# A change to a kernel

A Trainium2 kernel in Tile for eight cores. Each change is traced through the code before it is run; then its result is given, and at the end why.

## The inputs

From the reference program:

~~~python
kernel_name = 'mk_adaln_d1_jaxref_r8_e9f245'
_drawn_inputs = setup_float32
def setup_float32(seed: int=0):
    np.random.seed(seed)
    _w = jnp.asarray
    def _L0_attn_setup():
        import jax, jax.numpy as jnp
        import numpy as np
        B, T, D, H = (2, 256, 128, 16)
        DH = D // H
        key = jax.random.key(0)
        k1, k2, k3 = jax.random.split(key, 3)
        x = jax.random.normal(k1, (B, T, D), dtype=jnp.float32)
        Wqkv = jax.random.normal(k2, (D, 3 * D), dtype=jnp.float32) * (1.0 / np.sqrt(D))
        Wproj = jax.random.normal(k3, (D, D), dtype=jnp.float32) * (1.0 / np.sqrt(D))
        return {'x': x, 'Wqkv': Wqkv, 'Wproj': Wproj}
    _L0_attn_in = _L0_attn_setup()
    def _L0_ffn_setup():
        import jax, jax.numpy as jnp
        import numpy as np
        B, T, D, DFF, E = (4, 256, 128, 512, 8)
        key = jax.random.key(0)
        ks = jax.random.split(key, 4)
        s_in = 1.0 / np.sqrt(D)
        s_ff = 1.0 / np.sqrt(DFF)
        return {'x': jax.random.normal(ks[0], (B, T, D), dtype=jnp.float32), 'gate_W': jax.random.normal(ks[1], (D, E), dtype=jnp.float32) * s_in, 'gate_b': jnp.zeros((E,), dtype=jnp.float32), 'W1': jax.random.normal(ks[2], (E, D, DFF), dtype=jnp.float32) * s_in, 'b1': jnp.zeros((E, DFF), dtype=jnp.float32), 'W2': jax.random.normal(ks[3], (E, DFF, D), dtype=jnp.float32) * s_ff, 'b2': jnp.zeros((E, D), dtype=jnp.float32)}
    _L0_ffn_in = _L0_ffn_setup()
    _L0_c = _w((lambda *s: np.random.randn(*s).astype(np.float32) * 0.05)(16, 128))
    _L0_wmod = _w((lambda *s: np.random.randn(*s).astype(np.float32) * 0.05)(128, 6 * 128) * 128 ** (-0.5))
    _d = {'L0_attn_x': _L0_attn_in['x'], 'L0_attn_Wqkv': _L0_attn_in['Wqkv'], 'L0_attn_Wproj': _L0_attn_in['Wproj'], 'L0_ffn_gate_W': _L0_ffn_in['gate_W'], 'L0_ffn_gate_b': _L0_ffn_in['gate_b'], 'L0_ffn_W1': _L0_ffn_in['W1'], 'L0_ffn_b1': _L0_ffn_in['b1'], 'L0_ffn_W2': _L0_ffn_in['W2'], 'L0_ffn_b2': _L0_ffn_in['b2'], 'L0_c': _L0_c, 'L0_wmod': _L0_wmod}
    _x0 = _d['L0_attn_x']
    _d['L0_attn_x'] = jax.random.normal(jax.random.fold_in(jax.random.key(0), 1), (16, 512, 128), dtype=_x0.dtype)
    del _x0
    return _d
def setup_float32(seed=0):
    import zlib
    import numpy as np
    out = dict(_drawn_inputs(seed))
    spreads = {'L0_ffn_gate_b': (0.0, 0.1), 'L0_ffn_b1': (0.0, 0.483), 'L0_ffn_b2': (0.0, 0.333)}
    factors = {}
    for name, (base, spread) in spreads.items():
        noise = np.random.default_rng([zlib.crc32(name.encode()), seed]).standard_normal(out[name].shape)
        drawn = base * np.exp(spread * noise) if base else spread * noise
        out[name] = jnp.asarray(drawn.astype(out[name].dtype))
    for name, factor in factors.items():
        out[name] = (out[name] * factor).astype(out[name].dtype)
    return out
def setup_inputs():
    return {k: jnp.asarray(v).astype(jnp.bfloat16) for k, v in setup_float32(0).items()}
~~~

## The kernel

This version passes the check below.

~~~python
import contextlib
from concourse import mybir
import concourse.bass as bass
F32 = mybir.dt.float32
F16 = mybir.dt.float16
BF = mybir.dt.bfloat16
I32 = mybir.dt.int32
U32 = mybir.dt.uint32
AF = mybir.ActivationFunctionType
ALU = mybir.AluOpType
AX = mybir.AxisListType
ET = mybir.EngineType
SCALE = 1.0 / 8.0 ** 0.5
LIMIT = 80.0
CAPS = {"A": 128, "B": 96, "C": 64}
TILES = {"A": [(0, 0, 0), (0, 0, 1), (0, 1, 0), (0, 1, 1)], "B": [(1, 0, 0), (1, 0, 1), (1, 1, 0)], "C": [(1, 1, 1)]}
BATCH = {"A": 0, "B": 1, "C": 1}
PAIRED = {(0, 1): True, (1, 0): True, (0, 0): False, (1, 1): False}
LAG = 3
WARM = 900
def input_shard_spec():
    ax = ("core_a", "core_b", "hbm")
    return {"L0_attn_x": (ax, None, None), "L0_c": (ax, None)}
def kernel(tc, ins, outs):
    nc = tc.nc
    x, out = ins["L0_attn_x"], outs[0]
    PE, ACT, DVE, POOL, SP = nc.tensor, nc.scalar, nc.vector, nc.gpsimd, nc.sync
    with contextlib.ExitStack() as es:
        es.enter_context(tc.manual_schedule(engines={ET.PE, ET.Activation, ET.DVE, ET.Pool, ET.SP}))
        cp = es.enter_context(tc.sbuf_pool(name="const", bufs=1))
        wk = es.enter_context(tc.sbuf_pool(name="work", bufs=2))
        ps = es.enter_context(tc.psum_pool(name="ps", bufs=1))
        tags = ["m0", "m1", "m2"]
        def bank(lane, shape, dtype, name):
            return ps.tile(shape, dtype, name=name, tag=tags[lane], bufs=1)
        cols = [0.0]
        def mm(o, lhsT, rhs, start, stop):
            PE.matmul(o, lhsT=lhsT, rhs=rhs, start=start, stop=stop, skip_group_check=True)
            n = 1
            for d in rhs.shape[1:]:
                n *= d
            cols[0] += n * rhs.shape[0] / 128
        def tr(o, i, idn):
            PE.transpose(o, i, idn)
            cols[0] += 128
        x_sb = cp.tile([128, 4, 2, 128], BF, name="x_sb")
        cT = cp.tile([128, 2], BF, name="cT")
        wmod = cp.tile([128, 768], BF, name="wmod")
        wqkv = cp.tile([128, 384], BF, name="wqkv")
        wproj = cp.tile([128, 128], BF, name="wproj")
        gw = cp.tile([128, 8], BF, name="gw")
        gbr = cp.tile([1, 8], BF, name="gbr")
        b1p = cp.tile([64, 128], BF, name="b1p")
        b2r = cp.tile([64, 512], BF, name="b2r")
        b2c = cp.tile([2, 512], BF, name="b2c")
        w1 = cp.tile([128, 8, 512], BF, name="w1")
        w2 = cp.tile([128, 8, 4, 128], BF, name="w2")
        ident = cp.tile([128, 128], BF, name="ident")
        zer = cp.tile([128, 512], BF, name="zer")
        eps = cp.tile([128, 1], F32, name="eps")
        nhalf = cp.tile([128, 4], F32, name="nhalf")
        iota8 = cp.tile([128, 8], F32, name="iota8")
        iotaS = cp.tile([128, 1024], F16, name="iotaS")
        piota = {}
        for ch in "ABC":
            piota[ch] = cp.tile([128, 8], F32, name="piota" + ch)
        ones = cp.tile([128, 128], BF, name="ones")
        tri = cp.tile([128, 128], BF, name="tri")
        blk = cp.tile([128, 128], BF, name="blk")
        sel2 = cp.tile([2, 128], BF, name="sel2")
        pidx = cp.tile([128, 1], I32, name="pidx")
        hm = cp.tile([128, 8, 128], BF, name="hm")
        qm = cp.tile([128, 2, 4, 8, 128], BF, name="qm")
        kT = cp.tile([128, 2, 512], BF, name="kT")
        va = cp.tile([128, 2, 4, 16, 9], BF, name="va")
        outt = {ch: cp.tile([128, len(TILES[ch]), 128], BF, name="out" + ch) for ch in "ABC"}
        every = {ch: cp.tile([128, 8, len(TILES[ch]) * 128], BF, name="every" + ch) for ch in "ABC"}
        fl = cp.tile([128, 9], F32, name="fl")
        fbf = cp.tile([128, 16], BF, name="fbf")
        fev = cp.tile([128, 8, 16], BF, name="fev")
        obank = ps.tile([128, 2, 256], F32, name="obank", tag="o", bufs=1)
        def xload(b, g, s=None):
            if PAIRED[b, g]:
                SP.dma_start(out=x_sb[:, 2 * b + g], in_=x[b, 256 * g:256 * g + 256].rearrange("(p s) d -> p s d", s=2))
            elif s is None:
                SP.dma_start(out=x_sb[:, 2 * b + g], in_=x[b, 256 * g:256 * g + 256].rearrange("(s p) d -> p s d", s=2))
            else:
                SP.dma_start(out=x_sb[:, 2 * b + g, s], in_=x[b, 256 * g + 128 * s:256 * g + 128 * s + 128])
        with nc.allow_non_contiguous_dma("tiny transposed load of c"):
            ACT.dma_start(out=cT[:], in_=ins["L0_c"].rearrange("b d -> d b"))
        xload(0, 0, 0)
        ACT.dma_start(out=wmod[:], in_=ins["L0_wmod"][:, :])
        ACT.preload_act_table_set("natural_log_exp_and_others")
        xload(0, 0, 1)
        SP.dma_start(out=wqkv[:], in_=ins["L0_attn_Wqkv"][:, :])
        xload(0, 1)
        SP.dma_start(out=wproj[:], in_=ins["L0_attn_Wproj"][:, :])
        xload(1, 0)
        xload(1, 1)
        SP.dma_start(out=gw[:], in_=ins["L0_ffn_gate_W"][:, :])
        SP.dma_start(out=gbr[:], in_=ins["L0_ffn_gate_b"][None, :])
        for k in range(2):
            SP.dma_start(out=b1p[32 * k:32 * k + 32, :], in_=ins["L0_ffn_b1"].rearrange("e (c f) -> (e c) f", c=4))
            SP.dma_start(out=b2r[32 * k:32 * k + 1, :], in_=ins["L0_ffn_b2"][4 * k:4 * k + 4, :].rearrange("e d -> (e d)")[None, :])
        SP.dma_start(out=b2c[:].rearrange("p (j d) -> p j d", j=4), in_=ins["L0_ffn_b2"].rearrange("(j p) d -> p j d", p=2))
        SP.dma_start(out=w1[:], in_=ins["L0_ffn_W1"].rearrange("e d f -> d e f"))
        SP.dma_start(out=w2[:], in_=ins["L0_ffn_W2"].rearrange("e (c p) d -> p e c d", p=128))
        DVE.memset(zer[:], 0.0)
        DVE.memset(eps[:], 1e-5)
        POOL.memset(ident[:], 1.0)
        POOL.affine_select(ident[:], ident[:], pattern=[[-1, 128]], compare_op=ALU.is_equal, fill=0.0, base=0, channel_multiplier=1)
        POOL.iota(pidx[:], pattern=[[0, 1]], base=0, channel_multiplier=1)
        pv = cp.tile([128, 1], I32, name="pv")
        DVE.tensor_scalar(pv[:], pidx[:], 3, 7, op0=ALU.logical_shift_right, op1=ALU.bitwise_and)
        pvf = cp.tile([128, 1], F32, name="pvf")
        DVE.tensor_copy(pvf[:], pv[:])
        hmask = cp.tile([128, 8], F32, name="hmask")
        for v in range(8):
            DVE.tensor_scalar(hmask[:, v:v + 1], pvf[:], float(v), None, op0=ALU.is_equal)
        DVE.tensor_copy(hm[:], hmask[:].unsqueeze(2).to_broadcast([128, 8, 128]))
        POOL.memset(va[:, :, :, :, 8:9], 1.0)
        POOL.memset(nhalf[:], -0.5)
        def late_consts():
            POOL.memset(ones[:], 1.0)
            POOL.memset(tri[:], 1.0)
            POOL.affine_select(tri[:], tri[:], pattern=[[1, 128]], compare_op=ALU.is_gt, fill=0.0, base=0, channel_multiplier=-1)
            POOL.memset(blk[:], 1.0)
            bv = blk[:].rearrange("p (h c) -> p h c", c=8)
            POOL.affine_select(bv, bv, pattern=[[-8, 16], [0, 8]], compare_op=ALU.is_ge, fill=0.0, base=0, channel_multiplier=1)
            POOL.affine_select(bv, bv, pattern=[[8, 16], [0, 8]], compare_op=ALU.is_ge, fill=0.0, base=7, channel_multiplier=-1)
            POOL.memset(sel2[:], 1.0)
            POOL.affine_select(sel2[:], sel2[:], pattern=[[1, 128]], compare_op=ALU.is_ge, fill=0.0, base=0, channel_multiplier=-64)
            POOL.affine_select(sel2[:], sel2[:], pattern=[[-1, 128]], compare_op=ALU.is_ge, fill=0.0, base=63, channel_multiplier=64)
            POOL.iota(iota8[:], pattern=[[1, 8]], base=0, channel_multiplier=0, allow_small_or_imprecise_dtypes=True)
            POOL.iota(iotaS[:], pattern=[[1, 1024]], base=0, channel_multiplier=0, allow_small_or_imprecise_dtypes=True)
            for ch, st in (("A", 128), ("B", 96), ("C", 128)):
                POOL.iota(piota[ch][:], pattern=[[st, 8]], base=0, channel_multiplier=1, allow_small_or_imprecise_dtypes=True)
            POOL.memset(fbf[:], 0.0)
        sct = cp.tile([128, 2], F32, name="sct")
        scT = cp.tile([128, 2], BF, name="scT")
        modT = cp.tile([128, 6, 2], F32, name="modT")
        gbf = cp.tile([128, 2, 2], BF, name="gbf")
        wpb = cp.tile([128, 2, 128], BF, name="wpb")
        gbb = cp.tile([128, 2, 128], F32, name="gbb")
        aq = cp.tile([128, 5], F32, name="aq")
        ak = cp.tile([128, 5], F32, name="ak")
        def gates(L):
            gv = modT[:, 2:6:3, :]
            t1 = wk.tile([128, 2, 2], F32, name="gt1")
            t2 = wk.tile([128, 2, 2], F32, name="gt2")
            m = wk.tile([128, 2, 2], F32, name="gm")
            DVE.tensor_scalar_max(t1[:], gv, 0.25)
            DVE.tensor_scalar_min(t2[:], gv, -0.25)
            DVE.tensor_scalar(m[:], gv, 0.0, None, op0=ALU.is_ge)
            DVE.tensor_tensor(t1[:], t1[:], t2[:], op=ALU.subtract)
            DVE.tensor_tensor(t1[:], t1[:], m[:], op=ALU.mult)
            DVE.tensor_tensor(gbf[:], t1[:], t2[:], op=ALU.add)
            yield
            gp = bank(L, [128, 2, 2, 128], F32, "gp")
            for k in range(2):
                for b in range(2):
                    mm(gp[:, k, b], gbf[:, k, b:b + 1].to_broadcast([128, 128]), ident[:], True, True)
            DVE.tensor_tensor(wpb[:], gp[:, 0], wproj[:].unsqueeze(1).to_broadcast([128, 2, 128]), op=ALU.mult)
            DVE.tensor_copy(gbb[:], gp[:, 1])
        def stats(src, n):
            st = wk.tile([128, n, 6], F32, name="st", bufs=4)
            mv = wk.tile([128, n, 2], F32, name="mv", bufs=6)
            for i in range(n):
                DVE.bn_stats(st[:, i], src[:, i])
            for i in range(n):
                DVE.bn_aggr(mv[:, i], st[:, i])
            return mv
        def rstd(mv, n, on_act=False):
            rs = wk.tile([128, n], F32, name="rs", bufs=6)
            if on_act:
                ACT.activation(rs[:], mv[:, :, 1], AF.Ln, bias=eps[:])
                ACT.activation(rs[:], rs[:], AF.Exp, scale=-0.5)
            else:
                POOL.tensor_scalar(rs[:], mv[:, :, 1], 1e-5, None, op0=ALU.add)
                POOL.tensor_tensor(rs[:], rs[:], nhalf[:, 0:n], op=ALU.pow)
            return rs
        def apply_norm(dst, src, mv, rs, n):
            for i in range(n):
                DVE.tensor_scalar(dst[:, i], src[:, i], mv[:, i, 0:1], rs[:, i:i + 1], op0=ALU.subtract, op1=ALU.mult)
        def maxabs(o, i):
            DVE.tensor_reduce(o, i, axis=AX.X, op=ALU.max, apply_absolute_value=True)
        def qkv(L, b, g):
            gi = 2 * b + g
            src = x_sb[:, gi]
            mv = stats(src, 2)
            rs = rstd(mv, 2)
            yield
            yield
            xh = wk.tile([128, 2, 128], BF, name="xh")
            apply_norm(xh, src, mv, rs, 2)
            yield
            tp = bank(L, [128, 2, 128], BF, "tp")
            for s in range(2):
                tr(tp[:, s, :], xh[:, s], ident[:])
            hT = wk.tile([128, 256], BF, name="hT")
            if PAIRED[b, g]:
                DVE.tensor_scalar(hT[:].rearrange("d (p s) -> d p s", s=2), tp[:].rearrange("d s p -> d p s"), modT[:, 1, b:b + 1], modT[:, 0, b:b + 1], op0=ALU.mult, op1=ALU.add)
            else:
                DVE.tensor_scalar(hT[:], tp[:].rearrange("d s p -> d (s p)"), modT[:, 1, b:b + 1], modT[:, 0, b:b + 1], op0=ALU.mult, op1=ALU.add)
            yield
            qp = bank(L, [128, 2, 256], F32, "qp")
            mm(qp[:, 0], wqkv[:, 0:128], hT[:], True, True)
            mm(qp[:, 1], wqkv[:, 128:256], hT[:], True, True)
            qs = wk.tile([128, 256], BF, name="qs")
            DVE.tensor_copy(qs[:], qp[:, 0])
            DVE.tensor_copy(kT[:, b, 256 * g:256 * g + 256], qp[:, 1])
            yield
            vp = bank(L, [128, 2, 128], F32, "vp")
            for j in range(2):
                mm(vp[:, j], hT[:, 128 * j:128 * j + 128], wqkv[:, 256:384], True, True)
            for t in range(2):
                DVE.tensor_tensor(qm[:, b, 2 * g + t], qs[:, 128 * t:128 * t + 128].unsqueeze(1).to_broadcast([128, 8, 128]), hm[:], op=ALU.mult)
                if t == 0:
                    DVE.tensor_copy(va[:, b, 2 * g:2 * g + 2, :, 0:8], vp[:].rearrange("p j (h c) -> p j h c", c=8))
                else:
                    qdone.add((b, g))
                yield
            maxabs(aq[:, gi + 1:gi + 2], qs[:])
            maxabs(ak[:, gi + 1:gi + 2], kT[:, b, 256 * g:256 * g + 256])
        def guard(L):
            am = wk.tile([128, 2], F32, name="am")
            DVE.tensor_reduce(am[:, 0:1], aq[:], axis=AX.X, op=ALU.max)
            DVE.tensor_reduce(am[:, 1:2], ak[:], axis=AX.X, op=ALU.max)
            pr = wk.tile([128, 1], BF, name="pr")
            DVE.tensor_tensor(pr[:], am[:, 0:1], am[:, 1:2], op=ALU.mult)
            yield
            gp = bank(L, [128, 1], F32, "bnd")
            mm(gp[:], blk[:], pr[:], True, True)
            DVE.tensor_scalar(fl[:, 0:1], gp[:], LIMIT / SCALE, None, op0=ALU.is_ge)
        units = [(b, t, j, pr) for b in range(2) for t in range(4) for j in range(t + 1) for pr in range(2)]
        NX = len(units)
        stream = [("x",) + u for u in units] + [("g", ch, j) for ch in "ABC" for j in range(4)]
        sps, pbs, aTs, qdone = {}, {}, {}, {(0, 0)}
        tl, xds, hss, yss, yps, PTs, rows = {}, {}, {}, {}, {}, {}, {}
        def front(n):
            sp = ps.tile([128, 2, 512], F32, name="sp", tag="s%d" % (n % 2), bufs=1)
            sps[n] = sp
            u = stream[n]
            if u[0] == "x":
                _, b, t, j, pr = u
                while (b, t // 2) not in qdone:
                    turn()
                for ii in range(2):
                    r = slice(64 * ii, 64 * ii + 64)
                    mm(sp[:, ii], kT[r, b, 128 * j:128 * j + 128], qm[r, b, t, 4 * pr:4 * pr + 4].rearrange("p v q -> p (v q)"), True, True)
                return
            _, ch, j = u
            C = CAPS[ch]
            for k in range(2):
                e = 2 * j + k
                r = slice(32 * k, 32 * k + 32)
                mm(sp[:, k, 0:4 * C].rearrange("p (c q) -> p c q", c=4), b1p[r, :], ident[r, 32 * k + 4 * e:32 * k + 4 * e + 4].unsqueeze(2).to_broadcast([32, 4, C]), True, False)
            for k in range(2):
                e = 2 * j + k
                for c in range(4):
                    mm(sp[:, k, c * C:c * C + C], w1[:, e, 128 * c:128 * c + 128], xds[ch][:, C * e:C * e + C], False, c == 3)
        def mid(n):
            u = stream[n]
            sp = sps.pop(n)
            if u[0] == "x":
                _, b, t, j, pr = u
                pb = wk.tile([128, 2, 4, 128], BF, name="pb", bufs=6)
                ACT.activation(pb[:].rearrange("p i v q -> p (i v q)"), sp[:].rearrange("p i n -> p (i n)"), AF.Exp, scale=SCALE)
                if j == t:
                    m = pb[:].rearrange("p i v q -> p (i v) q")
                    POOL.affine_select(m, m, pattern=[[0, 8], [1, 128]], compare_op=ALU.is_ge, fill=0.0, base=0, channel_multiplier=-1)
                pbs[n] = pb
                return
            _, ch, j = u
            C = CAPS[ch]
            hs = wk.tile([128, 2, 4 * C], BF, name="hs" + ch, bufs=4)
            ACT.activation(hs[:], sp[:, :, 0:4 * C], AF.Gelu)
            hss[ch, j] = hs
        def back(n):
            u = stream[n]
            if u[0] == "x":
                _, b, t, j, pr = u
                o = obank[:, t % 2, 0:144].rearrange("p (h c) -> p h c", c=9)
                pb = pbs.pop(n)
                for ii in range(2):
                    for v in range(4):
                        h = 8 * ii + 4 * pr + v
                        mm(o[:, h], pb[:, ii, v], va[:, b, j, h], j == 0 and pr + ii + v == 0, j == t)
                if j == t and pr == 1:
                    push(0, lambda L: fin(L, b, t))
                return
            _, ch, j = u
            C, b = CAPS[ch], BATCH[ch]
            hs = hss.pop((ch, j))
            if C == 64:
                if j == 0:
                    yps[ch] = ps.tile([128, 4, 128], F32, name="yp", tag="m1", bufs=1)
                    mm(yps[ch][:].rearrange("p j d -> p (j d)"), sel2[:], b2c[:], True, False)
                    yss[ch] = wk.tile([128, 4, 128], BF, name="ysC", bufs=1)
                for c in range(4):
                    for k in range(2):
                        mm(yps[ch][64 * k:64 * k + 64, j], hs[:, k, c * C:c * C + C], w2[:, 2 * j + k, c], False, c == 3)
                if j == 3:
                    DVE.tensor_tensor(yss[ch][:], yps[ch][:], gbb[:, b:b + 1].to_broadcast([128, 4, 128]), op=ALU.mult)
                    push(1, lambda L: combine(L, ch))
                return
            if j == 0:
                yss[ch] = wk.tile([C, 8, 128], BF, name="ys" + ch, bufs=1)
            if j % 2 == 0:
                yps[ch] = ps.tile([128, 4, 128], F32, name="yp", tag="m%d" % (1 + j // 2), bufs=1)
                r = 32 * (j // 2)
                mm(yps[ch][0:C].rearrange("p j d -> p (j d)"), ones_row[r:r + 1, 0:C], b2r[r:r + 1, :], True, False)
            yp = yps[ch]
            for k in range(2):
                for c in range(4):
                    mm(yp[0:C, 2 * (j % 2) + k], hs[:, k, c * C:c * C + C], w2[:, 2 * j + k, c], False, c == 3)
            if j % 2 == 1:
                DVE.tensor_tensor(yss[ch][:, 2 * j - 2:2 * j + 2], yp[0:C], gbb[0:C, b:b + 1].to_broadcast([C, 4, 128]), op=ALU.mult)
            if j == 3:
                push(1, lambda L: combine(L, ch))
        ones_row = cp.tile([64, 128], BF, name="ones_row")
        POOL.memset(ones_row[:], 1.0)
        def fin(L, b, t):
            g, s2 = t // 2, t % 2
            o = obank[:, t % 2, 0:144].rearrange("p (h c) -> p h c", c=9)
            if (b, g) not in aTs:
                aTs[b, g] = wk.tile([128, 2, 128], BF, name="aT", bufs=4)
            aT = aTs[b, g]
            rc = wk.tile([128, 16], F32, name="rc")
            DVE.reciprocal(rc[:], o[:, :, 8])
            at = wk.tile([128, 16, 8], BF, name="at")
            DVE.tensor_tensor(at[:], o[:, :, 0:8], rc[:].unsqueeze(2).to_broadcast([128, 16, 8]), op=ALU.mult)
            yield
            tp = bank(L, [128, 128], BF, "atp")
            tr(tp[:], at[:].rearrange("p h c -> p (h c)"), ident[:])
            DVE.tensor_copy(aT[:, s2], tp[:])
            if (b, t) == (1, 2):
                push(2, lambda L: rest(L, "B", 1, 1, [0]))
            elif (b, t) == (1, 3):
                push(2, lambda L: rest(L, "C", 1, 1, [1]))
            elif s2 == 1:
                push(2, lambda L: rest(L, "A" if b == 0 else "B", b, g, [0, 1]))
        def rest(L, ch, b, g, ss):
            n, C = len(ss), CAPS[ch]
            k0 = TILES[ch].index((b, g, ss[0]))
            aT = aTs[b, g]
            pp = bank(L, [128, n, 128], F32, "pp")
            av = aT[:].rearrange("p s q -> p (s q)").rearrange("p (q s) -> p q s", s=2)
            for i, s in enumerate(ss):
                mm(pp[:, i], av[:, :, s] if PAIRED[b, g] else aT[:, s], wpb[:, b], True, True)
            x1 = wk.tile([128, n, 128], F32, name="x1", bufs=6)
            DVE.tensor_tensor(x1[:], pp[:], x_sb[:, 2 * b + g, ss[0]:ss[0] + n], op=ALU.add)
            mv = stats(x1, n)
            rs = rstd(mv, n)
            yield
            yield
            xh2 = wk.tile([128, n, 128], BF, name="xh2", bufs=6)
            apply_norm(xh2, x1, mv, rs, n)
            yield
            tp = bank(L, [128, n, 128], BF, "tp2")
            for i in range(n):
                tr(tp[:, i], xh2[:, i], ident[:])
            h2T = wk.tile([128, n, 128], BF, name="h2T")
            DVE.tensor_scalar(h2T[:], tp[:], modT[:, 4, b:b + 1], modT[:, 3, b:b + 1], op0=ALU.mult, op1=ALU.add)
            yield
            lg = bank(L, [128, n, 8], F32, "lg")
            for i in range(n):
                mm(lg[:, i], ones_row[0:1, :], gbr[:], i == 0, False)
                mm(lg[:, i], h2T[:, i], gw[:], False, True)
            m8 = wk.tile([128, n, 8], F32, name="m8")
            i8 = wk.tile([128, n, 8], U32, name="i8")
            i8f = wk.tile([128, n], F32, name="i8f", bufs=4)
            em = wk.tile([128, n, 8], BF, name="em", bufs=6)
            lgs = wk.tile([128, n, 8], F32, name="lgs")
            DVE.tensor_copy(lgs[:], lg[:])
            for i in range(n):
                DVE.max_with_indices(m8[:, i], i8[:, i], lgs[:, i])
            DVE.tensor_copy(i8f[:], i8[:, :, 0])
            for i in range(n):
                DVE.tensor_scalar(em[:, i], iota8[:], i8f[:, i:i + 1], None, op0=ALU.is_equal)
            for i in range(n):
                tl[ch, k0 + i] = dict(x1=x1[:, i], xh2=xh2[:, i], em=em[:, i])
            yield
            pos = bank(L, [128, n, 8], F32, "pos")
            first = True
            for i in range(n):
                for k in range(k0 + i):
                    mm(pos[:, i], ones[:], tl[ch, k]["em"], first, False)
                    first = False
                mm(pos[:, i], tri[:], em[:, i], first, True)
                first = False
            hb = wk.tile([128, n], BF, name="hb")
            DVE.tensor_scalar(hb[:], i8f[:], float(C), None, op0=ALU.mult)
            own = wk.tile([128, n], F32, name="own", bufs=4)
            lb = wk.tile([128, n], BF, name="lb")
            slot = wk.tile([128, n], F32, name="slot", bufs=4)
            junk = wk.tile([128, n, 8], F32, name="junk")
            P = wk.tile([128, n, 8 * C], BF, name="P" + ch, bufs=2)
            for i in range(n):
                DVE.scalar_tensor_tensor(junk[:, i], pos[:, i], 1.0, em[:, i], op0=ALU.mult, op1=ALU.mult, accum_out=own[:, i:i + 1])
            DVE.tensor_copy(lb[:], own[:])
            DVE.scalar_tensor_tensor(slot[:], i8f[:], float(C), own[:], op0=ALU.mult, op1=ALU.add)
            col = 1 + 4 * "ABC".index(ch) - (ch == "C") + k0
            DVE.tensor_scalar(fl[:, col:col + n], own[:], float(C), None, op0=ALU.is_ge)
            yield
            rp = bank(L, [128, n, 128], F32, "rp")
            for i in range(n):
                mm(rp[:, i], hb[:, i:i + 1].to_broadcast([128, 128]), ident[:], True, False)
                mm(rp[:, i], lb[:, i:i + 1].to_broadcast([128, 128]), ident[:], False, True)
            for i in range(n):
                DVE.tensor_scalar(P[:, i], iotaS[:, 0:8 * C], slot[:, i:i + 1], None, op0=ALU.is_equal)
                tl[ch, k0 + i]["P"] = P[:, i]
            if ch not in rows:
                rows[ch] = wk.tile([128, len(TILES[ch]), 128], F16, name="row" + ch, bufs=1)
            DVE.tensor_copy(rows[ch][:, k0:k0 + n], rp[:])
            if k0 + n == len(TILES[ch]):
                push(3, lambda L: dispatch(L, ch))
        def dispatch(L, ch):
            C, b, nt = CAPS[ch], BATCH[ch], len(TILES[ch])
            xd = wk.tile([128, 8 * C], BF, name="xd" + ch, bufs=1)
            S = 8 * C if C == 64 else 4 * C
            for h0 in range(0, 8 * C, S):
                dp = bank(L, [128, S], F32, "dp")
                for k in range(nt):
                    mm(dp[:], tl[ch, k]["xh2"], tl[ch, k]["P"][:, h0:h0 + S], k == 0, k == nt - 1)
                DVE.tensor_scalar(xd[:, h0:h0 + S], dp[:], modT[:, 4, b:b + 1], modT[:, 3, b:b + 1], op0=ALU.mult, op1=ALU.add)
                if h0 + S < 8 * C:
                    yield
            xds[ch] = xd
            yield
            PW, ne = (128, 4) if C == 64 else (C, 8)
            PT = wk.tile([PW, ne, nt * 128], BF, name="PT" + ch, bufs=1)
            for e in range(ne):
                DVE.tensor_scalar(PT[:, e], rows[ch][0:PW].rearrange("p k q -> p (k q)"), piota[ch][0:PW, e:e + 1], None, op0=ALU.is_equal)
                if e % 2 == 1:
                    yield
            PTs[ch] = PT
        def combine(L, ch):
            PT, ys = PTs[ch], yss[ch]
            nt, ne = len(TILES[ch]), 4 if CAPS[ch] == 64 else 8
            for k in range(nt):
                cps = bank(L, [128, 128], F32, "cps")
                for e in range(ne):
                    mm(cps[:], PT[:, e, 128 * k:128 * k + 128], ys[:, e], e == 0, e == ne - 1)
                DVE.tensor_tensor(outt[ch][:, k], cps[:], tl[ch, k]["x1"], op=ALU.add)
                yield
            send(ch)
        lanes = [None, None, None]
        queue = []
        def push(prio, make):
            queue.append((prio, len(queue), make))
        def step(i):
            if lanes[i] is None and queue:
                job = min(queue, key=lambda q: q[:2])
                queue.remove(job)
                lanes[i] = job[2](i)
            if lanes[i] is not None:
                try:
                    next(lanes[i])
                except StopIteration:
                    lanes[i] = None
        def turn():
            for i in range(3):
                step(i)
        def busy():
            return queue or any(l is not None for l in lanes)
        def fill(n):
            for _ in range(n):
                PE.matmul(obank[:, 0, 144:256], lhsT=ident[:], rhs=zer[:, 0:112], start=False, stop=True, skip_group_check=True)
                cols[0] += 112
        for _ in range(8):
            PE.matmul(obank[:].rearrange("p a b -> p (a b)"), lhsT=zer[:, 0:128], rhs=zer[:], start=True, stop=True, skip_group_check=True)
        xh0 = wk.tile([128, 2, 128], BF, name="xh0", bufs=1)
        hT0 = wk.tile([128, 2, 128], BF, name="hT0", bufs=1)
        tp0, qp0, mv0, rs0 = {}, {}, {}, {}
        ACT.activation(sct[:], cT[:], AF.Exp, scale=-1.0)
        mv0[0] = stats(x_sb[:, 0, 0:1], 1)
        rs0[0] = rstd(mv0[0], 1, True)
        DVE.tensor_scalar_add(sct[:], sct[:], 1.0)
        DVE.reciprocal(sct[:], sct[:])
        DVE.tensor_tensor(scT[:], sct[:], cT[:], op=ALU.mult)
        mps = bank(2, [128, 6, 2], F32, "mps")
        for j in range(6):
            mm(mps[:, j], wmod[:, 128 * j:128 * j + 128], scT[:], True, True)
        apply_norm(xh0[:, 0:1], x_sb[:, 0, 0:1], mv0[0], rs0[0], 1)
        mv0[1] = stats(x_sb[:, 0, 1:2], 1)
        rs0[1] = rstd(mv0[1], 1, True)
        DVE.tensor_copy(modT[:], mps[:])
        DVE.tensor_scalar_add(modT[:, 1:6:3], modT[:, 1:6:3], 1.0)
        apply_norm(xh0[:, 1:2], x_sb[:, 0, 1:2], mv0[1], rs0[1], 1)
        def mask0(s, v0, n):
            DVE.tensor_tensor(qm[:, 0, s, v0:v0 + n], qp0[s][:, 0:1].to_broadcast([128, n, 128]), hm[:, v0:v0 + n], op=ALU.mult)
        for s in range(2):
            tp0[s] = bank(s, [128, 128], BF, "tp")
            tr(tp0[s][:], xh0[:, s], ident[:])
        for s in range(2):
            DVE.tensor_scalar(hT0[:, s], tp0[s][:], modT[:, 1, 0:1], modT[:, 0, 0:1], op0=ALU.mult, op1=ALU.add)
        fill(6)
        for s in range(2):
            qp0[s] = bank(s, [128, 3, 128], F32, "qp")
            mm(qp0[s][:, 0], wqkv[:, 0:128], hT0[:, s], True, True)
            mm(qp0[s][:, 1], wqkv[:, 128:256], hT0[:, s], True, True)
            mm(qp0[s][:, 2], hT0[:, s], wqkv[:, 256:384], True, True)
        mask0(0, 0, 2)
        for v in (2, 3):
            ACT.activation(qm[:, 0, 0, v], qp0[0][:, 0], AF.Copy, scale=hmask[:, v:v + 1])
        DVE.tensor_copy(kT[:, 0, 0:128], qp0[0][:, 1])
        fill(10)
        cols[0] = 0.0
        front(0)
        mask0(0, 4, 4)
        fill(3)
        front(1)
        push(0, lambda L: qkv(L, 0, 1))
        step(2)
        late_consts()
        mid(0)
        DVE.tensor_copy(kT[:, 0, 128:256], qp0[1][:, 1])
        mask0(1, 0, 4)
        DVE.tensor_copy(va[:, 0, 0, :, 0:8], qp0[0][:, 2].rearrange("p (h c) -> p h c", c=8))
        mask0(1, 4, 4)
        DVE.tensor_copy(va[:, 0, 1, :, 0:8], qp0[1][:, 2].rearrange("p (h c) -> p h c", c=8))
        def rest0(L):
            for s in range(2):
                maxabs(aq[:, s:s + 1], qm[:, 0, s].rearrange("p v q -> p (v q)"))
                yield
            maxabs(ak[:, 0:1], kT[:, 0, 0:256])
            DVE.tensor_copy(ak[:, 1:2], ak[:, 0:1])
        push(1, gates)
        push(2, lambda L: qkv(L, 1, 0))
        push(2, rest0)
        push(4, lambda L: qkv(L, 1, 1))
        coll = [None, None]
        def send(ch):
            coll[0].remote_dma_broadcast_einops(every[ch][:], outt[ch][:].rearrange("p k d -> p (k d)"), remote_sem=coll[1]["ABC".index(ch)], repeat="R p n -> S p R n")
        NS = len(stream)
        for n in range(0, NX):
            cols[0] = 512.0
            if n > 0:
                mid(n)
            if n >= LAG:
                back(n - LAG)
            turn()
            if n < 5:
                step(2)
            if n == 30:
                push(4, guard)
            deficit = WARM - cols[0]
            if deficit > 60:
                fill(int(deficit / 112) + 1)
            if n + 2 < NX:
                front(n + 2)
        for n in range(NX - LAG, NX):
            back(n)
        while "A" not in xds:
            turn()
        with tc.collective(replica_groups=[list(range(8))], shared_outs=[every[c][:] for c in "ABC"] + [fev[:]], sems=4) as cc:
            coll[0], coll[1] = cc, cc.sems
            front(NX)
            front(NX + 1)
            while not (lanes[1] is None and lanes[2] is None):
                turn()
            tags[1], tags[2] = "o", "m0"
            for n in range(NX, NS + 1):
                if n < NS:
                    mid(n)
                turn()
                if n > NX:
                    back(n - 1)
                if n + 2 < NS:
                    while stream[n + 2][1] not in xds:
                        turn()
                    front(n + 2)
                turn()
            while busy():
                turn()
            fr = wk.tile([128, 1], BF, name="fr", bufs=1)
            DVE.tensor_reduce(fr[:], fl[:], axis=AX.X, op=ALU.max)
            fp = bank(1, [128, 1], F32, "fp")
            mm(fp[:], ones[:], fr[:], True, True)
            DVE.tensor_copy(fbf[:, 0:1], fp[:])
            cc.remote_dma_broadcast_einops(fev[:], fbf[:], remote_sem=cc.sems[3], repeat="R p n -> S p R n")
            for k, ch in enumerate("ABC"):
                cc.wait_inc(cc.sems[k], 16, acquire=[every[ch][:]])
            cc.wait_inc(cc.sems[3], 16, acquire=[fev[:]])
        def store(eng, ch, ks):
            b, g, s = TILES[ch][ks[0]]
            n = len(ks)
            src = every[ch][:, :, 128 * ks[0]:128 * ks[0] + 128 * n]
            ov = out[:, :, :].rearrange("(r b) t d -> b t r d", b=2)[b, 256 * g:256 * g + 256]
            if PAIRED[b, g]:
                eng.dma_start(out=ov.rearrange("(p s) r d -> p r s d", s=2), in_=src.rearrange("p r (s d) -> p r s d", s=2))
            else:
                for i in range(n):
                    eng.dma_start(out=ov[128 * (s + i):128 * (s + i) + 128], in_=src[:, :, 128 * i:128 * i + 128])
        store(SP, "A", [2, 3])
        store(ACT, "A", [0, 1])
        store(SP, "B", [0, 1])
        store(ACT, "B", [2])
        store(SP, "C", [0])
~~~

## The check

Each version is built for the chip and then run in the instruction-level simulator with its race detector on. The run must end, and the outputs must be finite and agree with the reference within bounds. A version can fail by a data race, a semaphore race, a deadlock, NaN or inf, wrong values, a read of memory that it has not written, or a refusal by the build. The simulator fills memory that was never written with NaN and refuses most reads of bytes that still belong to an earlier tile. Tile gives a tile its slot at its first write; tiles of one tag take their slots in the order in which the code first writes them, while other ready work may be reordered; a deadlock over slots is found when the kernel is built.

## Change 1, to the kernel above

~~~diff
--- before.py
+++ after.py
@@ -17,7 +17,7 @@
 BATCH = {"A": 0, "B": 1, "C": 1}
 PAIRED = {(0, 1): True, (1, 0): True, (0, 0): False, (1, 1): False}
 LAG = 3
-WARM = 900
+WARM = 1050
 def input_shard_spec():
     ax = ("core_a", "core_b", "hbm")
     return {"L0_attn_x": (ax, None, None), "L0_c": (ax, None)}
@@ -30,7 +30,7 @@
         cp = es.enter_context(tc.sbuf_pool(name="const", bufs=1))
         wk = es.enter_context(tc.sbuf_pool(name="work", bufs=2))
         ps = es.enter_context(tc.psum_pool(name="ps", bufs=1))
-        tags = ["m0", "m1", "m2"]
+        tags = ["m2", "m2", "m2"]
         def bank(lane, shape, dtype, name):
             return ps.tile(shape, dtype, name=name, tag=tags[lane], bufs=1)
         cols = [0.0]
@@ -491,13 +491,13 @@
         def mask0(s, v0, n):
             DVE.tensor_tensor(qm[:, 0, s, v0:v0 + n], qp0[s][:, 0:1].to_broadcast([128, n, 128]), hm[:, v0:v0 + n], op=ALU.mult)
         for s in range(2):
-            tp0[s] = bank(s, [128, 128], BF, "tp")
+            tp0[s] = ps.tile([128, 128], BF, name="tp", tag="m%d" % s, bufs=1)
             tr(tp0[s][:], xh0[:, s], ident[:])
         for s in range(2):
             DVE.tensor_scalar(hT0[:, s], tp0[s][:], modT[:, 1, 0:1], modT[:, 0, 0:1], op0=ALU.mult, op1=ALU.add)
         fill(6)
         for s in range(2):
-            qp0[s] = bank(s, [128, 3, 128], F32, "qp")
+            qp0[s] = ps.tile([128, 3, 128], F32, name="qp", tag="m%d" % s, bufs=1)
             mm(qp0[s][:, 0], wqkv[:, 0:128], hT0[:, s], True, True)
             mm(qp0[s][:, 1], wqkv[:, 128:256], hT0[:, s], True, True)
             mm(qp0[s][:, 2], hT0[:, s], wqkv[:, 256:384], True, True)
@@ -522,14 +522,12 @@
         DVE.tensor_copy(va[:, 0, 1, :, 0:8], qp0[1][:, 2].rearrange("p (h c) -> p h c", c=8))
         def rest0(L):
             for s in range(2):
-                maxabs(aq[:, s:s + 1], qm[:, 0, s].rearrange("p v q -> p (v q)"))
-                yield
+                maxabs(aq[:, s:s + 1], qp0[s][:, 0])
+            tags[:] = ["m0", "m1", "m2"]
+            yield
             maxabs(ak[:, 0:1], kT[:, 0, 0:256])
             DVE.tensor_copy(ak[:, 1:2], ak[:, 0:1])
-        push(1, gates)
-        push(2, lambda L: qkv(L, 1, 0))
-        push(2, rest0)
-        push(4, lambda L: qkv(L, 1, 1))
+        late = {3: (1, rest0), 5: (1, gates), 9: (2, lambda L: qkv(L, 1, 0)), 16: (4, lambda L: qkv(L, 1, 1)), 30: (4, guard)}
         coll = [None, None]
         def send(ch):
             coll[0].remote_dma_broadcast_einops(every[ch][:], outt[ch][:].rearrange("p k d -> p (k d)"), remote_sem=coll[1]["ABC".index(ch)], repeat="R p n -> S p R n")
@@ -541,11 +539,11 @@
             if n >= LAG:
                 back(n - LAG)
             turn()
-            if n < 5:
+            if n < 4:
                 step(2)
-            if n == 30:
-                push(4, guard)
-            deficit = WARM - cols[0]
+            if n in late:
+                push(*late[n])
+            deficit = (1400 if n < 8 else WARM) - cols[0]
             if deficit > 60:
                 fill(int(deficit / 112) + 1)
             if n + 2 < NX:
~~~

### Trace

1. The hunks in order.
 - `WARM = 1050`: only the count of filler matmuls into `obank[:, 0, 144:256]`.
 - `tags = ["m2", "m2", "m2"]`: every `bank()` tile goes to PSUM tag m2 until something rewrites the list.
 - `tp0[s]`, `qp0[s]`: explicit tags m0 and m1, the same tags as before.
 - `rest0`: reads `qp0[s][:, 0]` in PSUM instead of `qm`, writes `aq[:, 0:2]`, then sets `tags[:]` to m0, m1, m2. One yield instead of two.
 - `late`: rest0, gates, qkv(1,0), qkv(1,1) and guard are pushed at n = 3, 5, 9, 16 and 30 of the loop.
 - Loop: the extra `step(2)` stops at n < 4, and the filler target is 1400 for n < 8.

2. PSUM space. The tags are m0, m1, m2, o (one bank each) and s0, s1 (`[128, 2, 512]` F32, two banks each), which makes 8 banks. No new tag appears. `qp0` is 3·128·4 = 1536 bytes per partition, inside one 2 KiB bank.

3. Can some m0 or m1 tile be written in code before rest0's reads of `qp0`? That would make PE wait for a DVE read issued later. Lane schedule by hand: before the loop, `push(0, ... qkv(L, 0, 1))` and `step(2)` put qkv(0,1) in lane 2 and run step 1. Its `tp`, `qp` and `vp` use tags[2] = m2.
 - n=0: steps 2 and 3. n=1: steps 4 (tp) and 5 (qp). n=2: steps 6 (vp) and 7 (`qdone.add((0, 1))`). n=3: step 8 ends it; the extra `step(2)` finds the queue empty. Then rest0 is pushed.
 - n=4: `back(1)` has j == t == 0 and pr == 1, so fin(0,0) is pushed at priority 0. `turn()`: lane 0 takes fin, which only reads `obank` and yields; lane 1 takes rest0, which reads both `qp0` tiles and resets the tags.
 - n=5: lane 0 runs `tp = bank(L, ...)` with L = 0, now m0.
 The first new m0 tile is therefore coded after the last `qp0` read. Closed by `tags[:] = ["m0", "m1", "m2"]` standing after the two `maxabs` calls. The assignment is in place, so `bank` sees it.

4. While all lanes share m2, could one lane's tile still be unread when another lane writes? Only lane 2 creates bank tiles before n=5. `mps` is on m2 too, and `DVE.tensor_copy(modT[:], mps[:])` is coded before qkv's `tp`. Inside qkv every bank tile is read before the next yield: `vp` is read by the `va` copy in the t == 0 trip. No crossing.

5. Is `qp0` still whole when rest0 reads it? Its writers are the three `mm` calls per s; the next writer of m0 is fin's `atp`, which must wait for release. Tile's semaphores order PE's write after the DVE read. The reduce has one PSUM input, F32, shape `[128, 128]`, and an SBUF output `[128, 1]`. VectorE may read PSUM, as the Trainium skill's PSUM page allows.

6. Is the value right? `qm` holds q times the one-hot `hmask` over v, with v = (p >> 3) & 7, so each row keeps its q in exactly one v. The absolute maximum over 8·128 columns equals that over `qp0[s][:, 0]` up to bf16 rounding. It feeds only the `LIMIT / SCALE` flag. `aq` columns 0 and 1 come from rest0, and 2, 3, 4 from `gi + 1` for gi = 1, 2, 3. All five are written. `ak` likewise: 0 and 1 at n=5, where `kT[:, 0, 0:256]` is complete.

7. Does gates still write `wpb` and `gbb` before a `rest` reads them? rest0 and fin(0,0) both end in n=5's turn; gates is pushed after that turn. n=6: lane 0 runs the first half of gates. n=7: it runs `gp` on m0 and writes `wpb`, `gbb`. The first rest: t=1 ends with unit 5, `back(5)` at n=8 pushes fin(0,1), whose second step in n=9 pushes rest(A). Lane 1 can take it in that same turn. n=9 follows n=7, so `wpb` is written first. A margin of two trips remains.

8. Does any front lack its qkv? Units 0–5 are t = 0, 1; 6–19 t = 2, 3; 20–25 batch 1 t = 0, 1; 26–39 the rest.
 - front(6) at n=4 needs (0,1), added at n=2.
 - front(20) at n=18 needs (1,0): pushed at n=9, lane 0 from n=10, step 7 at n=16.
 - front(26) at n=24 needs (1,1): pushed at 16, starts at 17, step 7 at n=23.
 Were one late, `while ... not in qdone: turn()` finds it queued and ends. No endless loop in Python.

9. Does guard at n=30 read `aq` before qkv(1,1) writes column 4? Its step 8 comes at about n=24, before the push. Closed.

10. Work-pool rotation. `xh`, `hT`, `qs` have two slots; `qs` lives from step 5 to step 8. qkv(0,1) is gone at n=3, so at most qkv(1,0) and (1,1) overlap: two. `mv` and `rs` have 6, live for three steps. rest jobs start near n = 9, 23, 29, 35 and the end, each about seven turns, so `hb` and `lb` with two slots hold. `xh2`, `x1`, `em` have 6 slots for five rest jobs.

11. Filler. At most int((1400 − 512)/112) + 1 = 8 matmuls per trip. They write zeros with `start=False` into columns 144:256, which `fin` never uses (0:144). Their bank is also read by fin on DVE; Tile serialises accesses to one bank within a tensor. Each waits only on instructions coded earlier, so no cycle arises.

12. The tail. Does the tag switch `tags[1], tags[2] = "o", "m0"` get overwritten by rest0? No, rest0's assignment is at n=4. Could lane 1 write tag o before fin(1,3) reads `obank`? fin(1,3) has priority 0; it is taken by the first free lane at its next turn, and its first step reads `obank`. If lane 1 takes it, that read precedes its own `bank(1)`. A's dispatch is pushed around n=30 and fills `xds` soon after; otherwise the while loop turns. Semaphores and collective calls are untouched.

13. Weighing. No fault was found on any hunk. The riskiest new access is the late PSUM read `maxabs(aq[:, s:s + 1], qp0[s][:, 0])`, which holds m0 and m1 until n=4; the tag list pointing at m2 until that very code point closes it. The next is gates moved to n=5, its writes two trips ahead of their first reader. The forecast is a pass.

Verdict before the run: it passes the check (chance of passing: 93 in 100).

### Result

The version passed the check.

## Why change 1 passed

A near version deadlocked:

~~~text
concourse.bass_interp.DeadlockException: Deadlock detected!
Tile qp_250 (needed by I-251, InstMatmult from kernel.py::38) is waiting for a slot of tag 'm2' of pool 'ps' (bufs=1); all of that tag's slots are held by qp_246.
If the tiles on a line above must be live at the same time, raise bufs= for their tag or give some of them another tag.
Core 0, ins I-252, InstMatmult from kernel.py::38 deadlocked waiting for instruction I-251, InstMatmult from kernel.py::38 to start in instruction I-252
Core 0, ins I-253, InstMatmult from kernel.py::38 deadlocked waiting for instruction I-251, InstMatmult from kernel.py::38 to start in instruction I-253
[cut]
~~~

From that version to this one:

~~~diff
--- before.py
+++ after.py
@@ -492,5 +492,5 @@
             DVE.tensor_tensor(qm[:, 0, s, v0:v0 + n], qp0[s][:, 0:1].to_broadcast([128, n, 128]), hm[:, v0:v0 + n], op=ALU.mult)
         for s in range(2):
-            tp0[s] = bank(s, [128, 128], BF, "tp")
+            tp0[s] = ps.tile([128, 128], BF, name="tp", tag="m%d" % s, bufs=1)
             tr(tp0[s][:], xh0[:, s], ident[:])
         for s in range(2):
@@ -498,5 +498,5 @@
         fill(6)
         for s in range(2):
-            qp0[s] = bank(s, [128, 3, 128], F32, "qp")
+            qp0[s] = ps.tile([128, 3, 128], F32, name="qp", tag="m%d" % s, bufs=1)
             mm(qp0[s][:, 0], wqkv[:, 0:128], hT0[:, s], True, True)
             mm(qp0[s][:, 1], wqkv[:, 128:256], hT0[:, s], True, True)
~~~

While `tags` holds m2 for every lane, `qp0[0]` and `qp0[1]` must be alive together, and the easiest place to break that is the loop creating them. `tag="m%d" % s` gives them m0 and m1. The deciding rule comes from the message: live tiles of one tag need that many slots, and m2 has `bufs=1`.

The near version used `bank(s, ...)`, so both took m2. Its message says `qp_250`, needed by I-251, waits for the slot held by `qp_246`; the three ids between the two tiles match the three `mm` calls into `qp0[0]`, so these are `qp0[1]` and `qp0[0]`. The cycle, from the code: `qp0[0]` is released only after its late DVE reads, the `va[:, 0, 0, ...]` copy and rest0's `maxabs`. Both follow `DVE.tensor_copy(kT[:, 0, 128:256], qp0[1][:, 1])` on DVE, which needs matmuls into `qp0[1]`. Those wait for the slot. In the original kernel, `bank(s, ...)` was safe because `tags` read m0, m1, m2.

The other end also holds: rest0 reads both tiles at n=4 and only then restores `tags[:]`, so `atp` at n=5 is the first later m0 tile. A deadlock over slots is found when the kernel is built, so the near version never reaches a chip.

The trace in hindsight. The forecast was right. Step 3 decided it: its schedule recounts correctly, with rest0 pushed at n=3, run at n=4 and `atp` coded at n=5, so m0 and m1 stay with `qp0` until its last read. Step 4 likewise closes the shared m2. Step 1 only records that the explicit tags match the old ones; no step says what `bank(s, ...)` would have done under the new list, which the near run shows. The pass settles, for the simulator, the doubts in steps 7, 8 and 12 about gates, late qkv jobs and the tail's tags.

To carry over. When a tag list is collapsed to one single-slot tag, find every pair of tiles created through it that are alive together, and check that the first's last read does not sit on its engine behind a read of the second.
